# A change to a kernel

A Trainium2 kernel in Tile for eight cores. Each change is traced through the code before it is run; then its result is given, and at the end why.

## The inputs

From the reference program:

~~~python
kernel_name = 'mk_xattn_seq_d1_seqx_r2_d9de99'
~~~

The reference program's inputs, by name, type and shape, before any split over the cores:

~~~text
x: bfloat16 [16, 512, 1024]
ctx_2048: bfloat16 [16, 512, 1024]
L0_xattn_theta_w: bfloat16 [256, 512]
L0_xattn_theta_b: bfloat16 [256]
L0_xattn_phi_w: bfloat16 [256, 512]
L0_xattn_phi_b: bfloat16 [256]
L0_xattn_g_w: bfloat16 [256, 512]
L0_xattn_g_b: bfloat16 [256]
L0_xattn_w_w: bfloat16 [512, 256]
L0_xattn_w_b: bfloat16 [512]
L0_xattn_bn_gamma: bfloat16 [512]
L0_xattn_bn_beta: bfloat16 [512]
L0_xattn_bn_mean: bfloat16 [512]
L0_xattn_bn_var: bfloat16 [512]
~~~

## The kernel

This version passes the check below.

~~~python
from concourse import bass, mybir
from concourse.libnrt import ArmIdentity, get_fabric
from concourse.masks import make_identity
BF = mybir.dt.bfloat16
F32 = mybir.dt.float32
ADD = mybir.AluOpType.add
MULT = mybir.AluOpType.mult
SUB = mybir.AluOpType.subtract
IDENT = mybir.ActivationFunctionType.Identity
N_ARMS = 128
PRE = "L0_xattn_"
def input_shard_spec():
    return {
        "x": (("core_a", "core_b", "hbm"), None, None),
        "ctx_2048": (("core_a", "core_b", "hbm"), None, None),
    }
def kernel(tc, ins, outs):
    nc = tc.nc
    x, ctx = ins["x"], ins["ctx_2048"]
    out = outs[0]
    W = {k: ins[PRE + k] for k in (
        "theta_w", "theta_b", "phi_w", "phi_b", "g_w", "g_b", "w_w", "w_b",
        "bn_gamma", "bn_beta", "bn_mean", "bn_var")}
    NB, C, N = x.shape
    CI = W["theta_w"].shape[0]
    KT = C // 128
    CT = CI // 128
    NT = N // 128
    NCH = 2
    OPC = KT // NCH
    arms = [ArmIdentity(k, n=N_ARMS) for k in range(N_ARMS)]
    pa_of = {a.logical: a.pa for a in arms}
    fabric = get_fabric()
    pid = nc.sync.partition_id()
    is0 = pid == 0
    from contextlib import ExitStack
    with ExitStack() as es:
        const = es.enter_context(tc.tile_pool(name="const", bufs=1))
        io = es.enter_context(tc.tile_pool(name="io", bufs=1))
        work = es.enter_context(tc.tile_pool(name="work", bufs=1))
        rpool = es.enter_context(tc.tile_pool(name="rpool", bufs=1))
        pgps = es.enter_context(tc.tile_pool(name="pgps", bufs=2, space=bass.MemoryType.PSUM))
        mps = es.enter_context(tc.tile_pool(name="mps", bufs=2, space=bass.MemoryType.PSUM))
        ops = es.enter_context(tc.tile_pool(name="ops", bufs=4, space=bass.MemoryType.PSUM))
        recv = {}
        for r in range(1, 8):
            for c in range(NB * NCH):
                recv[r, c] = rpool.tile([128, OPC, N], BF, name=f"recv_{r}_{c}")
        wnat = {}
        for k in ("phi_w", "g_w"):
            wnat[k] = const.tile([128, CT, C], BF, name=f"nat_{k}")
            nc.sync.dma_start(wnat[k][:], W[k].rearrange("(t p) c -> p t c", p=128))
        ctx_sb, x_sb = [], []
        for b in range(NB):
            ctx_sb.append([io.tile([128, KT, N // 2], BF, name=f"ctx_{b}_{h}") for h in range(2)])
            x_sb.append(io.tile([128, KT, N], BF, name=f"x_{b}"))
        def load_ctx(b):
            for h in range(2):
                nc.sync.dma_start(ctx_sb[b][h][:], ctx[b].rearrange("(k p) n -> p k n", p=128)[:, :, h * 512:(h + 1) * 512])
        def load_x(b):
            nc.sync.dma_start(x_sb[b][:], x[b].rearrange("(k p) n -> p k n", p=128))
        load_ctx(0)
        wnat["theta_w"] = const.tile([128, CT, C], BF, name="nat_theta_w")
        nc.sync.dma_start(wnat["theta_w"][:], W["theta_w"].rearrange("(t p) c -> p t c", p=128))
        wnat["w_w"] = const.tile([128, KT, CI], BF, name="nat_w_w")
        nc.sync.dma_start(wnat["w_w"][:], W["w_w"].rearrange("(t p) c -> p t c", p=128))
        load_x(0)
        load_ctx(1)
        load_x(1)
        vecs = ["theta_b", "w_b", "bn_gamma", "bn_beta", "bn_mean", "bn_var"]
        nrow = CT + 5 * KT
        small = const.tile([128, 128], BF, name="small")
        col = {}
        r0 = 0
        nc.gpsimd.memset(small[:], 0.0)
        for k in vecs:
            n = W[k].shape[0] // 128
            nc.scalar.dma_start(small[r0:r0 + n, :], W[k].rearrange("(t p) -> t p", p=128))
            col[k] = (r0, n)
            r0 += n
        biasrow = const.tile([128, 2 * CI], BF, name="biasrow")
        nc.scalar.dma_start(biasrow[:, 0:CI], W["phi_b"][:].partition_broadcast(128))
        nc.scalar.dma_start(biasrow[:, CI:2 * CI], W["g_b"][:].partition_broadcast(128))
        ident = const.tile([128, 128], BF, name="ident")
        make_identity(nc, ident[:])
        smt = const.tile([128, nrow], F32, name="smt")
        pt = ops.tile([128, 128], BF, name="pt_small", tag="ops")
        nc.tensor.transpose(pt[:], small[:], ident[:])
        nc.vector.tensor_copy(smt[:], pt[:, 0:nrow])
        def cols(k):
            a, n = col[k]
            return smt[:, a:a + n]
        s_sc = const.tile([128, KT], F32, name="s_sc")
        cst = const.tile([128, KT], F32, name="cst")
        s_n = const.tile([128, KT], F32, name="s_n")
        nc.vector.tensor_scalar(s_sc[:], cols("bn_var"), 1e-5, None, ADD)
        nc.scalar.activation(s_sc[:], s_sc[:], mybir.ActivationFunctionType.Sqrt)
        nc.vector.reciprocal(s_sc[:], s_sc[:])
        nc.vector.tensor_tensor(s_sc[:], s_sc[:], cols("bn_gamma"), MULT)
        nc.vector.tensor_tensor(cst[:], cols("w_b"), cols("bn_mean"), SUB)
        nc.vector.tensor_tensor(cst[:], cst[:], s_sc[:], MULT)
        nc.vector.tensor_tensor(cst[:], cst[:], cols("bn_beta"), ADD)
        nc.vector.tensor_scalar(s_n[:], s_sc[:], 1.0 / N, None, MULT)
        pgT = const.tile([128, KT, 2 * CI], BF, name="pgT")
        thT = const.tile([128, KT, CI], BF, name="thT")
        wwT = const.tile([128, CT, C], BF, name="wwT")
        wws = const.tile([128, KT, CI], BF, name="wws")
        def transpose_w(name, dst, off):
            for k in range(KT):
                p = ops.tile([128, CI], BF, name="ptw", tag="ops")
                for t in range(CT):
                    nc.tensor.transpose(p[:, t * 128:(t + 1) * 128], wnat[name][:, t, k * 128:(k + 1) * 128], ident[:])
                if k % 2:
                    nc.vector.tensor_copy(dst[:, k, off:off + CI], p[:])
                else:
                    nc.scalar.copy(dst[:, k, off:off + CI], p[:])
        transpose_w("phi_w", pgT, 0)
        transpose_w("g_w", pgT, CI)
        def late_weights():
            transpose_w("theta_w", thT, 0)
            for t in range(KT):
                nc.vector.tensor_scalar(wws[:, t, :], wnat["w_w"][:, t, :], s_n[:, t:t + 1], None, MULT)
            for k in range(CT):
                p = ops.tile([128, C], BF, name="ptww", tag="ops")
                for t in range(KT):
                    nc.tensor.transpose(p[:, t * 128:(t + 1) * 128], wws[:, t, k * 128:(k + 1) * 128], ident[:])
                nc.vector.tensor_copy(wwT[:, k, :], p[:])
        ob = {}
        with tc.collective(
            replica_groups=[list(range(8))],
            shared_outs=[t[:] for t in recv.values()],
            sems=7 * NB * NCH,
        ) as cc:
            sem = {rc: cc.sems[i] for i, rc in enumerate(recv)}
            def send(c):
                for arm in tc.SwitchCoreId([mybir.EngineType.Pool], n=N_ARMS):
                    r = arm.logical % 8
                    dst = pa_of[arm.logical - r]
                    if r == 0:
                        if c == 0:
                            cc.wait_entry_barrier(synchronizes=[])
                        for q in range(1, 8):
                            cc.wait_inc(sem[q, c], bin(fabric.get_dma_mask(
                                pa_of[arm.logical + q].rid, int(pa_of[arm.logical + q].se_id),
                                arm.pa.rid, int(arm.pa.se_id))).count("1"), acquire=[recv[q, c][:]])
                    else:
                        mask = fabric.get_dma_mask(arm.pa.rid, int(arm.pa.se_id), dst.rid, int(dst.se_id))
                        cc.remote_dma(recv[r, c][:], ob[c][:], remote_sem=sem[r, c],
                                      pid=dst.pnc, routing_id=dst.rid, dma_engine_mask=mask)
            def store(src, b, j):
                nc.sync.dma_start(
                    out[b, j * OPC * 128:(j + 1) * OPC * 128, :].rearrange("(t p) n -> p t n", p=128),
                    src, cond=is0)
            def batch(b):
                pg = []
                mt = [mps.tile([128, CI], F32, name=f"mt{t}", tag="mps") for t in range(CT)]
                def mt_step(j):
                    for t in range(CT):
                        nc.tensor.matmul(mt[t][:], pg[j][:, CI + t * 128:CI + (t + 1) * 128], pg[j][:, 0:CI],
                                         start=(j == 0), stop=(j == NT - 1))
                for j in range(NT):
                    p = pgps.tile([128, 2 * CI], F32, name="p_pg", tag="pg")
                    src = ctx_sb[b][j // 4]
                    jj = j % 4
                    for k in range(KT):
                        nc.tensor.matmul(p[:], src[:, k, jj * 128:(jj + 1) * 128], pgT[:, k, :],
                                         start=(k == 0), stop=(k == KT - 1))
                    t = work.tile([128, 2 * CI], BF, name=f"pg_{b}_{j}", tag=f"pg_{j}")
                    nc.vector.tensor_tensor(t[:], p[:], biasrow[:], ADD)
                    pg.append(t)
                    if j >= 2:
                        mt_step(j - 2)
                mt_step(NT - 2)
                mt_step(NT - 1)
                if b == 0:
                    late_weights()
                th = work.tile([128, CT, N], BF, name=f"th_{b}")
                for t in range(CT):
                    for h in range(2):
                        p = ops.tile([128, 512], F32, name="p_th", tag="ops")
                        for k in range(KT):
                            nc.tensor.matmul(p[:], thT[:, k, t * 128:(t + 1) * 128], x_sb[b][:, k, h * 512:(h + 1) * 512],
                                             start=(k == 0), stop=(k == KT - 1))
                        a, _ = col["theta_b"]
                        nc.scalar.activation(th[:, t, h * 512:(h + 1) * 512], p[:], IDENT, bias=smt[:, a + t:a + t + 1])
                mts = work.tile([128, CT, CI], BF, name=f"mts_{b}")
                for t in range(CT):
                    nc.scalar.copy(mts[:, t, :], mt[t][:])
                bt = work.tile([128, CT, C], BF, name=f"bt_{b}")
                for t in range(CT):
                    p = mps.tile([128, C], F32, name="p_bt", tag="mps")
                    for k in range(CT):
                        nc.tensor.matmul(p[:], mts[:, k, t * 128:(t + 1) * 128], wwT[:, k, :],
                                         start=(k == 0), stop=(k == CT - 1))
                    nc.scalar.copy(bt[:, t, :], p[:])
                for j in range(NCH):
                    c = b * NCH + j
                    o = work.tile([128, OPC, N], BF, name=f"ob_{c}")
                    ob[c] = o
                    for i in range(OPC):
                        ot = j * OPC + i
                        for h in range(2):
                            p = ops.tile([128, 512], F32, name="p_o", tag="ops")
                            for k in range(CT):
                                nc.tensor.matmul(p[:], bt[:, k, ot * 128:(ot + 1) * 128], th[:, k, h * 512:(h + 1) * 512],
                                                 start=(k == 0), stop=(k == CT - 1))
                            nc.vector.scalar_tensor_tensor(
                                o[:, i, h * 512:(h + 1) * 512], p[:], cst[:, ot:ot + 1],
                                x_sb[b][:, ot, h * 512:(h + 1) * 512], ADD, ADD)
                    send(c)
                    store(o[:], b, j)
            batch(0)
            for c in range(NCH):
                for r in range(1, 8):
                    store(recv[r, c][:], r * NB, c)
            batch(1)
            for c in range(NCH):
                for r in range(1, 8):
                    store(recv[r, NCH + c][:], r * NB + 1, c)
~~~

## The check

Each version is built for the chip and then run in the instruction-level simulator with its race detector on. The run must end, and the outputs must be finite and agree with the reference within bounds. A version can fail by a data race, a semaphore race, a deadlock, NaN or inf, wrong values, a read of memory that it has not written, or a refusal by the build. The simulator fills memory that was never written with NaN and refuses most reads of bytes that still belong to an earlier tile. Tile gives a tile its slot at its first write; tiles of one tag take their slots in the order in which the code first writes them, while other ready work may be reordered; a deadlock over slots is found when the kernel is built.

## Change 1, to the kernel above

~~~diff
--- before.py
+++ after.py
@@ -1,3 +1,4 @@
+from contextlib import ExitStack
 from concourse import bass, mybir
 from concourse.libnrt import ArmIdentity, get_fabric
 from concourse.masks import make_identity
@@ -7,13 +8,20 @@
 MULT = mybir.AluOpType.mult
 SUB = mybir.AluOpType.subtract
 IDENT = mybir.ActivationFunctionType.Identity
+SQRT = mybir.ActivationFunctionType.Sqrt
+POOL = mybir.EngineType.Pool
 N_ARMS = 128
 PRE = "L0_xattn_"
+PLAN = [
+    [0, 1, 2, 3],
+    [4, 5, 6, 7],
+    [8, 9, 10, 11],
+    [None, 12, 13, 14],
+    [None, 15, None, None],
+]
+ROUNDS = len(PLAN)
 def input_shard_spec():
-    return {
-        "x": (("core_a", "core_b", "hbm"), None, None),
-        "ctx_2048": (("core_a", "core_b", "hbm"), None, None),
-    }
+    return {}
 def kernel(tc, ins, outs):
     nc = tc.nc
     x, ctx = ins["x"], ins["ctx_2048"]
@@ -21,86 +29,98 @@
     W = {k: ins[PRE + k] for k in (
         "theta_w", "theta_b", "phi_w", "phi_b", "g_w", "g_b", "w_w", "w_b",
         "bn_gamma", "bn_beta", "bn_mean", "bn_var")}
-    NB, C, N = x.shape
+    B, C, N = x.shape
     CI = W["theta_w"].shape[0]
     KT = C // 128
     CT = CI // 128
-    NT = N // 128
-    NCH = 2
-    OPC = KT // NCH
+    H = N // 2
+    NT = H // 128
     arms = [ArmIdentity(k, n=N_ARMS) for k in range(N_ARMS)]
     pa_of = {a.logical: a.pa for a in arms}
     fabric = get_fabric()
+    def mask_to(src, dst):
+        return fabric.get_dma_mask(src.rid, int(src.se_id), dst.rid, int(dst.se_id))
     pid = nc.sync.partition_id()
-    is0 = pid == 0
-    from contextlib import ExitStack
+    is0 = nc.sync.snap(pid == 0)
+    pair = nc.sync.snap(pid >> 1)
+    half = nc.sync.snap((pid & 1) * H)
+    def chunks(r):
+        return [[0], [1], [2], [3]] if r == 0 else [[0, 1], [2, 3]]
     with ExitStack() as es:
         const = es.enter_context(tc.tile_pool(name="const", bufs=1))
         io = es.enter_context(tc.tile_pool(name="io", bufs=1))
-        work = es.enter_context(tc.tile_pool(name="work", bufs=1))
+        work = es.enter_context(tc.tile_pool(name="work", bufs=2))
         rpool = es.enter_context(tc.tile_pool(name="rpool", bufs=1))
-        pgps = es.enter_context(tc.tile_pool(name="pgps", bufs=2, space=bass.MemoryType.PSUM))
+        pgps = es.enter_context(tc.tile_pool(name="pgps", bufs=3, space=bass.MemoryType.PSUM))
         mps = es.enter_context(tc.tile_pool(name="mps", bufs=2, space=bass.MemoryType.PSUM))
-        ops = es.enter_context(tc.tile_pool(name="ops", bufs=4, space=bass.MemoryType.PSUM))
-        recv = {}
-        for r in range(1, 8):
-            for c in range(NB * NCH):
-                recv[r, c] = rpool.tile([128, OPC, N], BF, name=f"recv_{r}_{c}")
+        ops = es.enter_context(tc.tile_pool(name="ops", bufs=3, space=bass.MemoryType.PSUM))
+        res = [rpool.tile([128, KT, N], BF, name=f"res_{b}") for b in range(B)]
+        mrecv = [rpool.tile([128, CT, CI], BF, name=f"mrecv_{r}") for r in range(ROUNDS)]
+        warm = const.tile([128, 512], BF, name="warm")
+        nc.vector.memset(warm[:], 0.0)
+        wp = ops.tile([128, 512], F32, name="wp", tag="ops")
+        for i in range(10):
+            nc.tensor.matmul(wp[:], warm[:, 0:128], warm[:], start=True, stop=True)
         wnat = {}
-        for k in ("phi_w", "g_w"):
-            wnat[k] = const.tile([128, CT, C], BF, name=f"nat_{k}")
+        def load_w(k, t):
+            wnat[k] = const.tile([128, t, W[k].shape[1]], BF, name=f"nat_{k}")
             nc.sync.dma_start(wnat[k][:], W[k].rearrange("(t p) c -> p t c", p=128))
-        ctx_sb, x_sb = [], []
-        for b in range(NB):
-            ctx_sb.append([io.tile([128, KT, N // 2], BF, name=f"ctx_{b}_{h}") for h in range(2)])
-            x_sb.append(io.tile([128, KT, N], BF, name=f"x_{b}"))
-        def load_ctx(b):
-            for h in range(2):
-                nc.sync.dma_start(ctx_sb[b][h][:], ctx[b].rearrange("(k p) n -> p k n", p=128)[:, :, h * 512:(h + 1) * 512])
-        def load_x(b):
-            nc.sync.dma_start(x_sb[b][:], x[b].rearrange("(k p) n -> p k n", p=128))
+        ctx_sb, x_sb = {}, {}
+        ctx_buf = [io.tile([128, KT, H], BF, name=f"ctx_{i}") for i in range(3)]
+        x_buf = [io.tile([128, KT, H], BF, name=f"x_{i}") for i in range(3)]
+        def batch_of(r):
+            row = PLAN[r]
+            first = next(p for p, b in enumerate(row) if b is not None)
+            have = [p for p, b in enumerate(row) if b is not None]
+            assert all(row[p] == row[first] + p - first for p in have)
+            if len(have) == 4:
+                return pair + row[0], None
+            cond = (pair >= have[0]) if have[-1] == 3 else (pair == have[0])
+            return (pair + (row[first] - first)) % B, cond
+        def load_ctx(r):
+            ctx_sb[r] = ctx_buf[r % 3]
+            b, cond = batch_of(r)
+            src = ctx[bass.ds(b, 1), :, bass.ds(half, H)].rearrange("b (k p) n -> p (b k) n", p=128)
+            kw = {} if cond is None else dict(cond=cond)
+            if r == 0:
+                for k in range(0, KT, 2):
+                    nc.sync.dma_start(ctx_sb[r][:, k:k + 2, :], src[:, k:k + 2, :], **kw)
+            else:
+                nc.sync.dma_start(ctx_sb[r][:], src, **kw)
+        def load_x(r):
+            x_sb[r] = x_buf[r % 3]
+            b, cond = batch_of(r)
+            kw = {} if cond is None else dict(cond=cond)
+            nc.sync.dma_start(x_sb[r][:], x[bass.ds(b, 1), :, bass.ds(half, H)].rearrange("b (k p) n -> p (b k) n", p=128), **kw)
+        load_w("phi_w", CT)
+        load_w("g_w", CT)
         load_ctx(0)
-        wnat["theta_w"] = const.tile([128, CT, C], BF, name="nat_theta_w")
-        nc.sync.dma_start(wnat["theta_w"][:], W["theta_w"].rearrange("(t p) c -> p t c", p=128))
-        wnat["w_w"] = const.tile([128, KT, CI], BF, name="nat_w_w")
-        nc.sync.dma_start(wnat["w_w"][:], W["w_w"].rearrange("(t p) c -> p t c", p=128))
+        load_w("theta_w", CT)
         load_x(0)
+        load_w("w_w", KT)
         load_ctx(1)
         load_x(1)
+        load_ctx(2)
+        load_x(2)
         vecs = ["theta_b", "w_b", "bn_gamma", "bn_beta", "bn_mean", "bn_var"]
         nrow = CT + 5 * KT
         small = const.tile([128, 128], BF, name="small")
         col = {}
         r0 = 0
         nc.gpsimd.memset(small[:], 0.0)
+        biasrow = const.tile([128, 2 * CI], BF, name="biasrow")
+        nc.gpsimd.dma_start(biasrow[:, 0:CI], W["phi_b"][:].partition_broadcast(128))
+        nc.gpsimd.dma_start(biasrow[:, CI:2 * CI], W["g_b"][:].partition_broadcast(128))
         for k in vecs:
             n = W[k].shape[0] // 128
-            nc.scalar.dma_start(small[r0:r0 + n, :], W[k].rearrange("(t p) -> t p", p=128))
+            nc.gpsimd.dma_start(small[r0:r0 + n, :], W[k].rearrange("(t p) -> t p", p=128))
             col[k] = (r0, n)
             r0 += n
-        biasrow = const.tile([128, 2 * CI], BF, name="biasrow")
-        nc.scalar.dma_start(biasrow[:, 0:CI], W["phi_b"][:].partition_broadcast(128))
-        nc.scalar.dma_start(biasrow[:, CI:2 * CI], W["g_b"][:].partition_broadcast(128))
         ident = const.tile([128, 128], BF, name="ident")
         make_identity(nc, ident[:])
-        smt = const.tile([128, nrow], F32, name="smt")
-        pt = ops.tile([128, 128], BF, name="pt_small", tag="ops")
-        nc.tensor.transpose(pt[:], small[:], ident[:])
-        nc.vector.tensor_copy(smt[:], pt[:, 0:nrow])
-        def cols(k):
-            a, n = col[k]
-            return smt[:, a:a + n]
-        s_sc = const.tile([128, KT], F32, name="s_sc")
-        cst = const.tile([128, KT], F32, name="cst")
-        s_n = const.tile([128, KT], F32, name="s_n")
-        nc.vector.tensor_scalar(s_sc[:], cols("bn_var"), 1e-5, None, ADD)
-        nc.scalar.activation(s_sc[:], s_sc[:], mybir.ActivationFunctionType.Sqrt)
-        nc.vector.reciprocal(s_sc[:], s_sc[:])
-        nc.vector.tensor_tensor(s_sc[:], s_sc[:], cols("bn_gamma"), MULT)
-        nc.vector.tensor_tensor(cst[:], cols("w_b"), cols("bn_mean"), SUB)
-        nc.vector.tensor_tensor(cst[:], cst[:], s_sc[:], MULT)
-        nc.vector.tensor_tensor(cst[:], cst[:], cols("bn_beta"), ADD)
-        nc.vector.tensor_scalar(s_n[:], s_sc[:], 1.0 / N, None, MULT)
+        for r in range(ROUNDS):
+            if None in PLAN[r]:
+                nc.gpsimd.memset(mrecv[r][:], 0.0)
         pgT = const.tile([128, KT, 2 * CI], BF, name="pgT")
         thT = const.tile([128, KT, CI], BF, name="thT")
         wwT = const.tile([128, CT, C], BF, name="wwT")
@@ -116,8 +136,26 @@
                     nc.scalar.copy(dst[:, k, off:off + CI], p[:])
         transpose_w("phi_w", pgT, 0)
         transpose_w("g_w", pgT, CI)
+        smt = const.tile([128, nrow], F32, name="smt")
+        s_sc = const.tile([128, KT], F32, name="s_sc")
+        cst = const.tile([128, KT], F32, name="cst")
+        s_n = const.tile([128, KT], F32, name="s_n")
+        def cols(k):
+            a, n = col[k]
+            return smt[:, a:a + n]
         def late_weights():
+            pt = ops.tile([128, 128], BF, name="pt_small", tag="ops")
+            nc.tensor.transpose(pt[:], small[:], ident[:])
+            nc.vector.tensor_copy(smt[:], pt[:, 0:nrow])
             transpose_w("theta_w", thT, 0)
+            nc.vector.tensor_scalar(s_sc[:], cols("bn_var"), 1e-5, None, ADD)
+            nc.scalar.activation(s_sc[:], s_sc[:], SQRT)
+            nc.vector.reciprocal(s_sc[:], s_sc[:])
+            nc.vector.tensor_tensor(s_sc[:], s_sc[:], cols("bn_gamma"), MULT)
+            nc.vector.tensor_tensor(cst[:], cols("w_b"), cols("bn_mean"), SUB)
+            nc.vector.tensor_tensor(cst[:], cst[:], s_sc[:], MULT)
+            nc.vector.tensor_tensor(cst[:], cst[:], cols("bn_beta"), ADD)
+            nc.vector.tensor_scalar(s_n[:], s_sc[:], 1.0 / N, None, MULT)
             for t in range(KT):
                 nc.vector.tensor_scalar(wws[:, t, :], wnat["w_w"][:, t, :], s_n[:, t:t + 1], None, MULT)
             for k in range(CT):
@@ -125,95 +163,109 @@
                 for t in range(KT):
                     nc.tensor.transpose(p[:, t * 128:(t + 1) * 128], wws[:, t, k * 128:(k + 1) * 128], ident[:])
                 nc.vector.tensor_copy(wwT[:, k, :], p[:])
-        ob = {}
+        n_sems = ROUNDS + sum(len(chunks(r)) * sum(b is not None for b in PLAN[r]) for r in range(ROUNDS))
         with tc.collective(
             replica_groups=[list(range(8))],
-            shared_outs=[t[:] for t in recv.values()],
-            sems=7 * NB * NCH,
+            shared_outs=[t[:] for t in res + mrecv],
+            sems=n_sems,
         ) as cc:
-            sem = {rc: cc.sems[i] for i, rc in enumerate(recv)}
-            def send(c):
-                for arm in tc.SwitchCoreId([mybir.EngineType.Pool], n=N_ARMS):
-                    r = arm.logical % 8
-                    dst = pa_of[arm.logical - r]
-                    if r == 0:
-                        if c == 0:
-                            cc.wait_entry_barrier(synchronizes=[])
-                        for q in range(1, 8):
-                            cc.wait_inc(sem[q, c], bin(fabric.get_dma_mask(
-                                pa_of[arm.logical + q].rid, int(pa_of[arm.logical + q].se_id),
-                                arm.pa.rid, int(arm.pa.se_id))).count("1"), acquire=[recv[q, c][:]])
-                    else:
-                        mask = fabric.get_dma_mask(arm.pa.rid, int(arm.pa.se_id), dst.rid, int(dst.se_id))
-                        cc.remote_dma(recv[r, c][:], ob[c][:], remote_sem=sem[r, c],
-                                      pid=dst.pnc, routing_id=dst.rid, dma_engine_mask=mask)
-            def store(src, b, j):
-                nc.sync.dma_start(
-                    out[b, j * OPC * 128:(j + 1) * OPC * 128, :].rearrange("(t p) n -> p t n", p=128),
-                    src, cond=is0)
-            def batch(b):
+            free = list(cc.sems)
+            msem = [free.pop() for _ in range(ROUNDS)]
+            osem = {(r, p, c): free.pop() for r in range(ROUNDS) for p in range(4) if PLAN[r][p] is not None
+                    for c in range(len(chunks(r)))}
+            def exchange(r, src):
+                for arm in tc.SwitchCoreId([POOL], n=N_ARMS):
+                    k = arm.logical % 8
+                    if PLAN[r][k // 2] is None:
+                        continue
+                    dst = pa_of[arm.logical ^ 1]
+                    cc.remote_dma(mrecv[r][:], src[:], remote_sem=msem[r],
+                                  pid=dst.pnc, routing_id=dst.rid, dma_engine_mask=mask_to(arm.pa, dst))
+                    cc.wait_inc(msem[r], mask_to(dst, arm.pa).bit_count(), acquire=[mrecv[r][:]])
+            def send(r, c, ts, ob):
+                for arm in tc.SwitchCoreId([POOL], n=N_ARMS):
+                    k = arm.logical % 8
+                    root = arm.logical - k
+                    if k == 0:
+                        for p in range(4):
+                            b = PLAN[r][p]
+                            if b is None:
+                                continue
+                            who = [2 * p + h for h in range(2) if 2 * p + h]
+                            total = sum(mask_to(pa_of[root + q], arm.pa).bit_count() for q in who)
+                            acq = [res[b][:, ts[0]:ts[-1] + 1, :]] if p else [res[b][:, t, H:N] for t in ts]
+                            cc.wait_inc(osem[r, p, c], total, acquire=acq)
+                    elif PLAN[r][k // 2] is not None:
+                        b = PLAN[r][k // 2]
+                        h = k % 2
+                        dst = pa_of[root]
+                        cc.remote_dma_fused([bass.RemoteDMATransfer(
+                            dma_engine_mask=mask_to(arm.pa, dst),
+                            pieces=[([ob[:, t, 0:H]],
+                                     [bass.Dst(res[b][:, t, h * H:(h + 1) * H], rid=dst.rid, pnc=dst.pnc,
+                                               write_sem=osem[r, k // 2, c].sem)]) for t in ts])])
+            def stores(r):
+                for ts in chunks(r):
+                    for b in PLAN[r]:
+                        if b is not None:
+                            nc.sync.dma_start(
+                                out[b, ts[0] * 128:(ts[-1] + 1) * 128, :].rearrange("(t p) n -> p t n", p=128),
+                                res[b][:, ts[0]:ts[-1] + 1, :], cond=is0)
+            def round_(r):
                 pg = []
-                mt = [mps.tile([128, CI], F32, name=f"mt{t}", tag="mps") for t in range(CT)]
+                mt = mps.tile([128, CT, CI], F32, name="mt", tag="mps")
                 def mt_step(j):
                     for t in range(CT):
-                        nc.tensor.matmul(mt[t][:], pg[j][:, CI + t * 128:CI + (t + 1) * 128], pg[j][:, 0:CI],
-                                         start=(j == 0), stop=(j == NT - 1))
+                        nc.tensor.matmul(mt[:, t, :], pg[j][:, CI + t * 128:CI + (t + 1) * 128], pg[j][:, 0:CI],
+                                         start=(j == 0 and t == 0), stop=(j == NT - 1), skip_group_check=True)
                 for j in range(NT):
                     p = pgps.tile([128, 2 * CI], F32, name="p_pg", tag="pg")
-                    src = ctx_sb[b][j // 4]
-                    jj = j % 4
                     for k in range(KT):
-                        nc.tensor.matmul(p[:], src[:, k, jj * 128:(jj + 1) * 128], pgT[:, k, :],
+                        nc.tensor.matmul(p[:], ctx_sb[r][:, k, j * 128:(j + 1) * 128], pgT[:, k, :],
                                          start=(k == 0), stop=(k == KT - 1))
-                    t = work.tile([128, 2 * CI], BF, name=f"pg_{b}_{j}", tag=f"pg_{j}")
+                    t = work.tile([128, 2 * CI], BF, name=f"pg_{j}", tag=f"pg_{j}")
                     nc.vector.tensor_tensor(t[:], p[:], biasrow[:], ADD)
                     pg.append(t)
-                    if j >= 2:
-                        mt_step(j - 2)
-                mt_step(NT - 2)
+                    if j:
+                        mt_step(j - 1)
                 mt_step(NT - 1)
-                if b == 0:
+                mpart = work.tile([128, CT, CI], BF, name="mpart")
+                nc.scalar.copy(mpart[:], mt[:])
+                exchange(r, mpart)
+                if r == 0:
                     late_weights()
-                th = work.tile([128, CT, N], BF, name=f"th_{b}")
+                th = work.tile([128, CT, H], BF, name="th")
+                a, _ = col["theta_b"]
                 for t in range(CT):
-                    for h in range(2):
-                        p = ops.tile([128, 512], F32, name="p_th", tag="ops")
-                        for k in range(KT):
-                            nc.tensor.matmul(p[:], thT[:, k, t * 128:(t + 1) * 128], x_sb[b][:, k, h * 512:(h + 1) * 512],
-                                             start=(k == 0), stop=(k == KT - 1))
-                        a, _ = col["theta_b"]
-                        nc.scalar.activation(th[:, t, h * 512:(h + 1) * 512], p[:], IDENT, bias=smt[:, a + t:a + t + 1])
-                mts = work.tile([128, CT, CI], BF, name=f"mts_{b}")
-                for t in range(CT):
-                    nc.scalar.copy(mts[:, t, :], mt[t][:])
-                bt = work.tile([128, CT, C], BF, name=f"bt_{b}")
+                    p = ops.tile([128, H], F32, name="p_th", tag="ops")
+                    for k in range(KT):
+                        nc.tensor.matmul(p[:], thT[:, k, t * 128:(t + 1) * 128], x_sb[r][:, k, :],
+                                         start=(k == 0), stop=(k == KT - 1))
+                    nc.scalar.activation(th[:, t, :], p[:], IDENT, bias=smt[:, a + t:a + t + 1])
+                mts = work.tile([128, CT, CI], BF, name="mts")
+                nc.vector.tensor_tensor(mts[:], mt[:], mrecv[r][:], ADD)
+                bt = work.tile([128, CT, C], BF, name="bt")
                 for t in range(CT):
                     p = mps.tile([128, C], F32, name="p_bt", tag="mps")
                     for k in range(CT):
                         nc.tensor.matmul(p[:], mts[:, k, t * 128:(t + 1) * 128], wwT[:, k, :],
                                          start=(k == 0), stop=(k == CT - 1))
                     nc.scalar.copy(bt[:, t, :], p[:])
-                for j in range(NCH):
-                    c = b * NCH + j
-                    o = work.tile([128, OPC, N], BF, name=f"ob_{c}")
-                    ob[c] = o
-                    for i in range(OPC):
-                        ot = j * OPC + i
-                        for h in range(2):
-                            p = ops.tile([128, 512], F32, name="p_o", tag="ops")
-                            for k in range(CT):
-                                nc.tensor.matmul(p[:], bt[:, k, ot * 128:(ot + 1) * 128], th[:, k, h * 512:(h + 1) * 512],
-                                                 start=(k == 0), stop=(k == CT - 1))
-                            nc.vector.scalar_tensor_tensor(
-                                o[:, i, h * 512:(h + 1) * 512], p[:], cst[:, ot:ot + 1],
-                                x_sb[b][:, ot, h * 512:(h + 1) * 512], ADD, ADD)
-                    send(c)
-                    store(o[:], b, j)
-            batch(0)
-            for c in range(NCH):
-                for r in range(1, 8):
-                    store(recv[r, c][:], r * NB, c)
-            batch(1)
-            for c in range(NCH):
-                for r in range(1, 8):
-                    store(recv[r, NCH + c][:], r * NB + 1, c)
+                if PLAN[r][0] is not None:
+                    ob = res[PLAN[r][0]]
+                else:
+                    ob = io.tile([128, KT, H], BF, name=f"ob_{r}", tag="ob")
+                for c, ts in enumerate(chunks(r)):
+                    for t in ts:
+                        p = ops.tile([128, H], F32, name="p_o", tag="ops")
+                        for k in range(CT):
+                            nc.tensor.matmul(p[:], bt[:, k, t * 128:(t + 1) * 128], th[:, k, :],
+                                             start=(k == 0), stop=(k == CT - 1))
+                        nc.vector.scalar_tensor_tensor(ob[:, t, 0:H], p[:], cst[:, t:t + 1], x_sb[r][:, t, :], ADD, ADD)
+                    send(r, c, ts, ob)
+            for r in range(ROUNDS):
+                round_(r)
+                if r + 3 < ROUNDS:
+                    load_ctx(r + 3)
+                    load_x(r + 3)
+                stores(r)
~~~

### Trace

1. Hunks in order.
- Header: adds `SQRT`, `POOL` and `PLAN` (5 rounds by 4 core pairs, batches 0..15). `input_shard_spec` returns `{}`, so each core sees all of `x`.
- Setup: `B`, `H = N // 2`, `NT = H // 128`, `mask_to`, and snapped `is0`, `pair`, `half`. Pools: work bufs 2, pgps 3, ops 3, mps 2.
- Buffers: 16 `res`, 5 `mrecv`, `warm`/`wp`, three `ctx_buf`, three `x_buf`; loads at runtime offsets, some with `cond`.
- Small loads move to the gpsimd queue; `mrecv` of the rounds holding `None` is set to zero.
- Scale and bias preparation moves into `late_weights`.
- Collective: `exchange` swaps partial M inside a pair; `send` uses `remote_dma_fused`; `stores` writes from `res`; `wait_entry_barrier` is gone.
- `round_`: `mt` becomes one tile with a single start flag; `mpart`, `mts`, and `ob` in `res` or a tile of tag `ob`.

2. Shapes. `p_pg` is [128, 2*CI] F32 in one bank and `p_bt` is [128, C] F32, so the fitting sizes are CI=256, C=512, N=1024. Then KT=4, CT=2, H=512, NT=4. The old code had 8 shards of NB=2, so B=16, which matches `PLAN`.

3. SBUF bytes per partition.
- `res` 16*8192=131072; `mrecv` 5*1024=5120; `warm` 1024; natural weights 4*2048=8192.
- ctx and x buffers 6*4096=24576; `ob` 4096; `small`+`ident` 512; `biasrow` 1024.
- `pgT` 4096; `thT`, `wwT`, `wws` 6144; `smt` and the vectors under 512.
- work: 2*(4*1024+1024+2048+1024+2048)=20480.
- Total about 206850, against about 208 KiB. It fits with about 6 KB left.

PSUM is 3+2+3=8 banks, exactly full.

4. `mt` is [128,2,256] F32 = 2048 bytes, one bank. Does the second group lose its sum? `start=(j == 0 and t == 0)` clears the bits of the whole bank over all four quadrants. At j=0, t=1 the bits of columns 256..511 are clear, so the matmul overwrites and sets them. For j=1..3 both halves add. The PSUM page of the Trainium skill names this idiom for disjoint columns: `first_mm` only on the first matmul issued there. Both t write one bank from one engine and stay in queue order. Closed.

5. Slots of tag `mps`: mt(0) takes A, p_bt t=0 takes B, and p_bt t=1 takes A once `mts` has been read from `mt`. mt(1) takes B after the copy to `bt`. `mts` needs `mrecv`, which needs `exchange`, which needs `mpart`, copied from `mt` earlier. No slot cycle. `mts` has one PSUM and one SBUF input, which is legal on VectorE; the ScalarE copy and the VectorE read of that bank are ordered by the bank tracker.

6. Arithmetic. Each core sums M over 512 context columns. `exchange` sends the bf16 partial to `arm.logical ^ 1`, and `mts` adds the local fp32 part. Both members hold the full M, scaled by 1/N with N=1024 through `s_n`. `x` is cut by `half`, so core 2p+h produces columns h*512..h*512+511, and the destination slice `h * H:(h + 1) * H` agrees. Rounding one partial to bf16 precedes a sum that was rounded to bf16 anyway.

7. Conditional loads. Row 3: `have`=[1,2,3], condition pair>=1, index (pair+11)%16, giving 12, 13, 14. Row 4: `have`=[1], condition pair==1, index (pair+14)%16, giving 15; pairs 2 and 3 give 0 and 1, in range and skipped. Does a skipped load leave NaN? r=3 uses buffer 0 and r=4 buffer 1, both loaded unconditionally in rounds 0 and 1. An idle pair computes finite waste from old batches. Its `mrecv` is zeroed by the memset. Closed.

8. Is the memset of `mrecv[3]` racing with the peer's write? It precedes the collective, and `mrecv` is in `shared_outs`; the peer's write in round 3 also follows the round-0 exchange. The memsets stand earlier on the Pool engine than the pair's exchange. What the entry barrier attaches to `shared_outs` is not printed; the ready signal is what this rests on.

9. The barrier call. In the passing code only arm r=0, which sends nothing, called `wait_entry_barrier`; the sending arms used `remote_dma` without it. Now every core, core 0 included, issues `remote_dma` in `exchange(0)`, and `send(0, ...)` stands later on each core. A fused write reaches core 0 only after the sender's own earlier `remote_dma`. No core is left as a bare receiver.

10. Semaphores. 5 for `msem`, plus 4*4 + 2*4 + 2*4 + 2*3 + 2*1 = 40, gives 45 = `n_sems`. `ROUNDS` pops and the `osem` keys use exactly those, in the same order on every core. Each is waited once. `osem[r,p,c]` receives both cores of pair p (only core 1 for p=0), and `total` sums both popcounts, so a partial set cannot satisfy it provided each sender adds its popcount.

11. Does a fused transfer of two pieces add twice? For r=0, `ts` has one entry. For r>=1 it has two, each with a `Dst` naming the same `write_sem`, while the wait is still one popcount per sender. One increment per engine and transfer makes the wait exact; one per piece would make it early. The body of `remote_dma_fused` is not printed, and the Trainium skill does not say. The transfer is one object with one mask, which agrees with the popcount.

12. Can the Pool waits form a cycle? Core 0 in `send(0,0)` waits for the chunks of cores 1..7, which depend on their pair's `exchange(0)` only; core 0 gave its part before. `exchange(1)` of core 0 follows, and core 1 waits there without holding anything core 0 awaits. Round 4: core 0 waits only for p=1, cores 2 and 3, which both send. Core 1 sends nothing in rounds 3 and 4, and no wait names it there. No cycle.

13. Overlap in `res`. On core 0, round 0 writes `res[0][:, t, 0:H]` locally and core 1 writes H:N; pairs 1..3 write `res[4..]`... this needs correction.

14. Row 0 of `PLAN` is [0,1,2,3], so pairs 1..3 write `res[1..3]` in round 0; core 0 next writes `res[4]` and `res[8]` locally. Each `res[b]` of core 0 has one owner per half. On cores 1..7 `res[0]`, `res[4]`, `res[8]` are local scratch which nobody writes remotely. In rounds 3 and 4 core 0 writes `ob`, leaving 12..15 to the senders. `stores` reads after the vector writes and after `acquire` of the other ranges, with `cond=is0`. Closed.

15. Reuse of remote sources: `mpart` has two slots, so round 2 rewrites round 0's; `ob` has one slot, rewritten in round 4. The remote calls take those tiles as operands, so their releases depend on them. `x_buf` and `ctx_buf` are reloaded after `round_(r)` as the same tiles, so the loads wait for the readers.

16. Preparation order: `late_weights` runs in round 0 before `th` uses `smt`, and before `wwT`, `thT` and `cst` are read. `warm` is set to zero before its matmuls; `wp` is never read. The gpsimd DMAs keep their dtype and follow the memset of `small`.

17. Weighing. No certain fault follows from the printed lines. The riskiest new access is core 0's store of chunks received as two fused pieces, closed by `cc.wait_inc(osem[r, p, c], total, acquire=acq)` if each transfer counts once per engine; otherwise a semaphore race comes first. The forecast is a pass, with that count as the main doubt.

Verdict before the run: it passes the check (chance of passing: 66 in 100).

### Result

The version passed the check.

## Why change 1 passed

A near version read memory that it had not written, or went out of bounds:

~~~text
concourse.bass_interp.WorkerFailure: Worker process crashed during simulation: 1 (exit code 1), 2 (exit code 1), 7 (exit code 1), 8 (exit code 1)
Worker 1 raised RuntimeError: Attempt to read data for sbuf tensor ctx_3_1320 (id: 57) accessed memory that's potentially conflicting with
- ctx_0_155 (line 79, id: 30)
(The other workers' errors are in this exception's `raised`, and on stderr.)
~~~

From that version to this one:

~~~diff
--- before.py
+++ after.py
@@ -67,4 +67,6 @@
             nc.sync.dma_start(wnat[k][:], W[k].rearrange("(t p) c -> p t c", p=128))
         ctx_sb, x_sb = {}, {}
+        ctx_buf = [io.tile([128, KT, H], BF, name=f"ctx_{i}") for i in range(3)]
+        x_buf = [io.tile([128, KT, H], BF, name=f"x_{i}") for i in range(3)]
         def batch_of(r):
             row = PLAN[r]
@@ -77,5 +79,5 @@
             return (pair + (row[first] - first)) % B, cond
         def load_ctx(r):
-            ctx_sb[r] = io.tile([128, KT, H], BF, name=f"ctx_{r}", tag="ctx", bufs=3)
+            ctx_sb[r] = ctx_buf[r % 3]
             b, cond = batch_of(r)
             src = ctx[bass.ds(b, 1), :, bass.ds(half, H)].rearrange("b (k p) n -> p (b k) n", p=128)
@@ -87,5 +89,5 @@
                 nc.sync.dma_start(ctx_sb[r][:], src, **kw)
         def load_x(r):
-            x_sb[r] = io.tile([128, KT, H], BF, name=f"x_{r}", tag="x", bufs=3)
+            x_sb[r] = x_buf[r % 3]
             b, cond = batch_of(r)
             kw = {} if cond is None else dict(cond=cond)
~~~

The easiest place to break is the conditional load. In rounds 3 and 4, `load_ctx` and `load_x` run with `cond`, so a pair whose plan entry is `None` skips the DMA, yet `round_` still runs its matmuls on `ctx_sb[r]` and `x_sb[r]`.

What keeps that right is `ctx_sb[r] = ctx_buf[r % 3]` with its `x_buf` twin. Rounds 3 and 4 use the very tiles that rounds 0 and 1 filled without a condition. An idle pair therefore reads finite bytes of its own tile, and its result is never sent.

The near version made a new tile per round, `io.tile([128, KT, H], BF, name=f"ctx_{r}", tag="ctx", bufs=3)`. With three slots the fourth tile reuses the first one's slot. Where the DMA was skipped, the bytes still belonged to the earlier tile, and the message says so: a read of `ctx_3_1320` conflicts with `ctx_0_155`. Workers 1, 2, 7 and 8 crashed; worker 1's error names round 3's tile. A worker 8 is listed among eight cores, so the numbering seems to run from 1; in core order workers 1 and 2 would be cores 0 and 1, pair 0, idle in round 3, and workers 7 and 8 cores 6 and 7, pair 3, idle only in round 4, whose errors are not printed. The rule comes from the message and the stated check: most reads of bytes that belong to an earlier tile are refused.

On a chip. No chip run of this version is shown, and a pass in the simulator leaves that open.

The trace in hindsight. The deciding step is 7, which asks whether a skipped load leaves bad bytes and closes it with buffers 0 and 1 already loaded in rounds 0 and 1; step 15 adds that they are the same tiles.

Step 3's total holds as an upper bound: its items sum to 206336 bytes before `smt` and the vectors, and its allowance of 512 for these makes 206848, which fits about 208 KiB.
False: step 12, "core 0 waits". `cc.wait_inc` by default holds no engine; later accesses of the acquired buffers wait.
Step 13 broke off and was corrected by 14.

Steps 8 and 11 rested on unprinted bodies. The pass settles for the checker the two-piece count in step 11 and the `mrecv` memset order in step 8.

To carry over. When a load becomes conditional on the core, check what a core that skips it reads afterwards: a rotating tag gives a new tile with no write, whereas a fixed tile keeps its earlier finite contents.
